# A change to a kernel

A Trainium2 kernel in raw Bass. Each change is traced through the code before it is run; then its result is given, and at the end why.

## The kernel

This version passes the check below. Parts that the changes do not touch are left out, as marked.

~~~python
from contextlib import ExitStack
import concourse.bass as bass
from concourse import mybir
P = 128
F32 = mybir.dt.float32
I32 = mybir.dt.int32
BF16 = mybir.dt.bfloat16
U32 = mybir.dt.uint32
ALU = mybir.AluOpType
ACT = mybir.ActivationFunctionType
AX = mybir.AxisListType
ONE_TAG = 0x40000000
DST_BITS = 13
# ... lines 14 to 19 stand in the diff
    E = src.shape[0]
    H, D, _ = W_heads.shape
    HD = H * D
    HID = W1.shape[1]
    NE = Wg.shape[1]
    NT = -(-N // P)
    LASTP = N - (NT - 1) * P
    KF = C // P
    KH = HD // P
    HR = HD + H
    HR2 = C + 4
    MC = HID // P
    EP = 125
    EC = E // EP
    SC = 1024
    PC = SC - EC
    FB = SC.bit_length() - 1
    GT = 2
    UG = 8
    NG = -(-((E + NT * (GT * P - 1)) // (GT * P)) // UG) * UG
    NTL = NG * GT
    US = UG * GT
    HV = H - 3
    SURPLUS = ((NT * P + P - 1) << DST_BITS) | PAD_DST | ONE_TAG
    assert EP * EC == E and P * PC >= NT * (GT * P - 1) and NTL <= SC and N <= NT * P < PAD_DST
# ... lines 45 to 47 left out
    BT = 4
    NB1 = -(-NT // BT)
    NB2 = -(-((N + NE * (P - 1)) // P) // BT)
    TT = NB2 * BT
    T_SURPLUS = (NE << DST_BITS) | PAD_DST | ONE_TAG
    assert P * TPC >= NE * (P - 1) and TT <= TC and NB2 % 2 == 0 and NB1 % 2 == 1
    XR = 2 * C + 2
    with ExitStack() as ctx:
        def sb(name, shape, dt=F32):
            return ctx.enter_context(nc.sbuf_tensor(name, shape, dt))
        def ps(name, shape, dt=F32):
            return ctx.enter_context(nc.psum_tensor(name, shape, dt))
        def sem(name):
            return ctx.enter_context(nc.semaphore(name))
        h1_dram = nc.dram_tensor("h1_rows", (NT * P, HR), F32, kind="Internal").ap()
        h2_dram = nc.dram_tensor("h2_rows", (NT * P, HR2), F32, kind="Internal").ap()
        tok_dram = nc.dram_tensor("token_rows", (NT * P, XR), F32, kind="Internal").ap()
        order_dram = nc.dram_tensor("token_order", (P * TC,), F32, kind="Internal").ap()
        WD0 = (NT + 1) * C
        arena = sb("arena", [P, max((NT + 1) * HD, WD0 + NE * MC * C)])
        xn = arena[:, 0:NT * C].rearrange("p (t f) -> p t f", t=NT)
        wraw = arena[:, NT * C:NT * C + KH * C].rearrange("p (c f) -> p c f", c=KH)
        wo0 = NT * C + KH * C
        woraw = arena[:, wo0:wo0 + KF * HD].rearrange("p (m f) -> p m f", m=KF)
        wd_sb = arena[:, WD0:WD0 + NE * MC * C]
        work = sb("work", [P, US * HR])
# ... lines 74 to 80 stand in the diff
        padwini = work[:, 3 * EC + 3 * PC:3 * EC + 4 * PC].bitcast(I32)
        def ring(n, width, depth=2):
# ... lines 83 to 102 stand in the diff
        iota = sb("iota", [P, P])
        iotai = work[:, 3 * EC + 4 * PC:3 * EC + 4 * PC + P].bitcast(I32)
        ones = sb("ones", [P, P])
        wT = sb("wT", [P, KF, HD + 2 * H])
        amat = sb("amat", [P, KH, 2 * H])
# ... lines 108 to 113 stand in the diff
        gcol = sb("gcol", [P, KH])
        becol = sb("becol", [P, KH])
        goutb, beoutb = wT[:, 0, 0:C], wT[:, 1, 0:C]
        stats = sb("stats", [P, NT, 6])
        mean = sb("mean", [P, NT])
        var = sb("var", [P, NT])
        rstd = sb("rstd", [P, NT])
        tmp = sb("tmp", [P, NT])
        xnT = work[:, 8 * HD:9 * HD].rearrange("p (s k q) -> p s k q", s=2, k=KF)
        hrow = ring(11 * HD, HR)
        hraw = ring(11 * HD + 2 * HR, HR)
        bias1 = work[:, 9 * HD:9 * HD + HR]
# ... lines 126 to 131 stand in the diff
        xT = [k[:, :].rearrange("p (k q) -> p k q", k=KF) for k in keys]
        cnt = sb("cnt", [P, NT])
        tot = sb("tot", [P, NT + 1])
        toti = sb("toti", [P, NT], I32)
        padf = sb("padf", [P, NT])
        padcum = sb("padcum", [P, NT])
        zeros = sb("zeros", [P, NT])
        sgn = sb("sgn", [P, 1])
        sgni = sb("sgni", [P, 1], I32)
        dst_idx = sb("dst_idx", [P, NTL], I32)
        src_lo = sb("src_lo", [P, NTL])
        win_i = sb("win_i", [P, NG], I32)
        win_pe = sb("win_pe", [P, NG // 4], I32)
        win_dve = sb("win_dve", [P, NG // 4], I32)
        staged = sb("staged", [P, 2, US // 2], I32)
# ... lines 147 to 149 left out
        s_rest = keys[0][:, 0:2 * (NT + 1) * H].rearrange("p (a n) -> p a n", a=2)
# ... lines 151 to 153 left out
        scaled = sb("scaled", [P, 2 * GT * HD])
        scaled1 = scaled[:, :].rearrange("p (s u f) -> p s u f", s=2, u=GT)
        scaled2 = scaled[:, 0:2 * GT * P].rearrange("p (s u f) -> p s u f", s=2, u=GT)
        w1_sb = scaled[:, :].rearrange("p (k f) -> p k f", k=KF)
        assert 2 * GT * HD == KF * HID
        b1c = sb("b1c", [P, MC])
        wg_sb = sb("wg_sb", [P, MC, NE])
        bg_sb = sb("bg_sb", [NE, 1])
# ... lines 162 to 167 stand in the diff
        picki = sb("picki", [P, NT], I32)
        tpadno = sb("tpadno", [P, TPC], I32)
        tpadnof = sb("tpadnof", [P, TPC])
# ... lines 171 to 176 stand in the diff
        st_from = sb("st_from", [P, 2, BT], I32)
        st_to = sb("st_to", [P, 2, BT], I32)
        orow = arena[:, 0:2 * BT * C].rearrange("p (s c) -> p s c", s=2 * BT)
        bd_sb = arena[0:1, 2 * BT * C:(2 * BT + NE) * C]
        big = ps("big", [P, 4, 512])
        tps = ps("tps", [P, 2, 512])
# ... lines 183 to 193 left out
        class Agg:
            def __init__(self, n):
                self.staged = sem(f"idx_staged{n}")
                self.got = [sem(f"got{n}_{c}") for c in range(US)]
# ... lines 198 to 206 left out
                self.mm = sem(f"agg_mm{n}")
                self.added = sem(f"added{n}")
        agg = [Agg(1), Agg(2)]
        sums, centred = sem("sums"), sem("centred")
        x1_scaled, x1t_mm, elu_act, elu_u, h2_mm, h2_ready = (sem("x1_scaled"), sem("x1t_mm"), sem("elu_act"),
# ... lines 212 to 218 stand in the diff
        xn2_ready, xn2T_mm, xn2T_ready = sem("xn2_ready"), sem("xn2T_mm"), sem("xn2T_ready")
        up_mm, up_ready, lg_mm, lg_ready = sem("up_mm"), sem("up_ready"), sem("lg_mm"), sem("lg_ready")
        tok_stored = [sem("tok_stored0"), sem("tok_stored1")]
        lexp_asked, lexp_done, prob_ready, prob_stored = (sem("lexp_asked"), sem("lexp_done"), sem("prob_ready"),
                                                          sem("prob_stored"))
# ... lines 224 to 227 left out
        xt2_mm, xt2_ready, up2_mm, up2_ready = sem("xt2_mm"), sem("xt2_ready"), sem("up2_mm"), sem("up2_ready")
        y_mm, o_ready, sto_done, out_done = sem("y_mm"), sem("o_ready"), sem("sto_done"), sem("out_done")
        def wait(eng, s, n):
            if not (isinstance(n, int) and n <= 0):
                eng.wait_ge(s, n)
        def pool_wait(s, n):
# ... lines 234 to 239 stand in the diff
            step(0, 0)
            step(1, 1)
            m = n // 2
            with eng.Fori(1, m) as i:
                step(2 * i, 0)
                step(2 * i + 1, 1)
            for t in range(2 * m, n + extra):
                step(t, t % 2)
# ... lines 248 to 255 left out
        def cols(t, width):
            return bass.ds(t * width, width)
# ... lines 258 to 273 left out
        gb_in, lgT_ready, lgt_mm = sem("gb_in"), sem("lgT_ready"), sem("lgt_mm")
        pool_gate, s_split = sem("pool_gate"), sem("s_split")
        br2_ready, y_batch, bd_in = sem("br2_ready"), sem("y_batch"), sem("bd_in")
# ... lines 277 to 290 left out
        def _(sp):
            sp.dma_start(srcdst[0:EP, 0, :], src.rearrange("(p c) -> p c", p=EP)).then_inc(edges_in, 16)
            sp.dma_start(srcdst[0:EP, 1, :], dst.rearrange("(p c) -> p c", p=EP)).then_inc(edges_in, 16)
            sp.wait_ge(zero_x, 2)
            sp.dma_start(xn[:, 0:NT - 1, :], x[0:(NT - 1) * P, :].rearrange("(t p) f -> p t f", p=P)).then_inc(x_in, 16)
            sp.dma_start(xn[0:LASTP, NT - 1, :], x[(NT - 1) * P:N, :]).then_inc(x_in, 16)
            sp.dma_start(wraw, W_heads.rearrange("h d f -> (h d) f").rearrange("(c p) f -> p c f", p=P)).then_inc(w_in, 16)
            sp.dma_start(woraw, W_out.rearrange("(m p) f -> p m f", p=P)).then_inc(w_in, 16)
            def column(to, v):
                sp.dma_start(to, v.rearrange("(c p) -> p c", p=P), allow_slow_non_contiguous=True).then_inc(w_in, 16)
# ... lines 301 to 315 left out
            def store1(t, j):
                wait(sp, biased, t + 1)
                sp.dma_start(h1_dram[cols(t, P), :], hrow[:, j, :]).then_inc(h_stored[j], 16)
            steps(sp, NT, 0, store1)
            for to, vec in ((goutb, g_out), (beoutb, beta_out)):
                sp.dma_start(to, vec.rearrange("(o n) -> o n", o=1).broadcast_to([P, C])).then_inc(gb_in, 16)
            def store2(t, j):
                wait(sp, h2_ready, t + 1)
                sp.dma_start(h2_dram[cols(t, P), :], hrow[:, j, 0:HR2]).then_inc(h2_stored[j], 16)
            steps(sp, NT, 0, store2)
            sp.wait_ge(h2_mm, NT)
            for e in range(NE):
                sp.dma_start(wd_sb[:, e * MC * C:(e + 1) * MC * C].rearrange("p (c f) -> p c f", c=MC),
# ... lines 329 to 353 stand in the diff
            sp.wait_ge(order_out, 16)
            sp.dma_start(tord[:, :].bitcast(F32), order_dram.rearrange("(c p) -> p c", p=P),
                         allow_slow_non_contiguous=True).then_inc(order_in, 16)
            sp.wait_ge(out_done, 16 * TT)
        @block.gpsimd
        def _(pool):
# ... lines 360 to 366 left out
            pool.iota(padno, pattern=[[1, PC]], base=0, channel_multiplier=PC).then_inc(consts, 1)
# ... lines 368 to 371 left out
            pool.memset(s_tab[:, NT * H:(NT + 1) * H], 0.0).then_inc(consts, 1)
            pool.memset(s_tab2[:, NT:NT + 1], 0.0).then_inc(consts, 1)
            pool.memset(hrow[:, :, :], 0.0).then_inc(consts, 1)
            def add_bias(t, j):
                pool_wait(h_ready, t + 1)
                if isinstance(t, int):
# ... lines 378 to 380 left out
                pool.tensor_tensor(hrow[:, j, 0:HR], hraw[:, j, :], bias1[:, 0:HR], ALU.add).then_inc(biased, 1)
            pool.wait_ge(bias_ready, 1)
            steps(pool, NT, 0, add_bias)
            def gathers(a, table, rows, width, used):
                def turn(i):
                    for half in range(2):
                        lo = half * (US // 2)
                        first = UG * i + half * (UG // 2)
                        pool_wait(used, first - UG // 2)
                        pool.tensor_copy(staged[:, half, :], dst_idx[:, bass.ds(US * i + lo, US // 2)]).then_inc(a.staged, 1)
                        pool_wait(a.staged, 2 * i + half + 1)
                        for c in range(lo, lo + US // 2):
                            pool.indirect_dma_start(rows[:, c, 0:width], None, table[:, :],
                                                    bass.IndirectOffsetOnAxis(ap=staged[:, half, c - lo:c - lo + 1].bitcast(U32),
# ... lines 395 to 400 left out
            pool.wait_ge(h_stored[1], 16 * (NT // 2))
            gathers(agg[0], h1_dram, got1, HR, agg[0].mm)
            pool.wait_ge(h2_stored[0], 16 * ((NT + 1) // 2))
            pool.wait_ge(h2_stored[1], 16 * (NT // 2))
            gathers(agg[1], h2_dram, got2, HR2, agg[1].mm)
# ... lines 406 to 413 stand in the diff
                    pool_wait(o_ready, BT * (b - 1))
                    pool.tensor_copy(st_from[:, j, :], tok_from[:, bass.ds(BT * b, BT)]).then_inc(st_done, 1)
                    pool_wait(st_done, b + 1)
                    for q in range(BT):
                        c = BT * j + q
                        pool.indirect_dma_start(tok[:, c, :], None, tok_dram[:, :],
                                                bass.IndirectOffsetOnAxis(ap=st_from[:, j, q:q + 1].bitcast(U32), axis=0)
                                                ).then_inc(tok_in[c], 16)
                if is_in(b - 1, NB2):
                    k = 1 - j
                    pool_wait(out_done, 16 * BT * (b - 1))
                    pool.tensor_copy(st_to[:, k, :], tok_to[:, bass.ds(BT * (b - 1), BT)]).then_inc(sto_done, 1)
                    pool_wait(sto_done, b)
                    for q in range(BT):
                        pool_wait(o_ready, BT * (b - 1) + q + 1)
                        pool_wait(out_done, 16 * (BT * (b - 1) + q))
                        pool.indirect_dma_start(out[:, :], bass.IndirectOffsetOnAxis(ap=st_to[:, k, q:q + 1].bitcast(U32), axis=0),
                                                orow[:, BT * k + q, :], None, bounds_check=N - 1, oob_is_err=False
                                                ).then_inc(out_done, 16)
            steps(pool, NB2, 1, tokens)
        @block.vector
        def _(v):
            def done(ins):
                chain[0] += 1
                return ins.then_inc(dve, 1)
            def settle():
                v.wait_ge(dve, chain[0])
            asked = [0]
            def inverse_root(var_, y, t_):
# ... lines 443 to 450 left out
                done(v.tensor_tensor(t_, y, y, ALU.mult))
                settle()
                done(v.tensor_tensor(t_, t_, var_, ALU.mult))
                settle()
                done(v.tensor_scalar(t_, t_, -0.5, 1.5, ALU.mult, ALU.add))
                settle()
                done(v.tensor_tensor(y, y, t_, ALU.mult))
                settle()
            def finish_stats():
                settle()
                done(v.tensor_tensor(mean[:, :], stats[:, :, 1], stats[:, :, 4], ALU.add))
                done(v.tensor_tensor(tmp[:, :], stats[:, :, 1], stats[:, :, 4], ALU.subtract))
                done(v.tensor_tensor(var[:, :], stats[:, :, 2], stats[:, :, 5], ALU.add))
                settle()
                done(v.tensor_scalar(mean[:, :], mean[:, :], 0.5, None, ALU.mult))
                done(v.tensor_tensor(tmp[:, :], tmp[:, :], tmp[:, :], ALU.mult))
                done(v.tensor_scalar(var[:, :], var[:, :], 1.0 / C, LN_EPS, ALU.mult, ALU.add))
                settle()
                done(v.scalar_tensor_tensor(var[:, :], tmp[:, :], 0.25, var[:, :], ALU.mult, ALU.add))
                inverse_root(var[:, :], rstd[:, :], tmp[:, :])
                v.sem_inc(rstd_done, 1)
            v.wait_ge(edges_in, 32)
            v.wait_ge(consts, 10)
            done(v.memset(zeros[:, :], 0.0))
# ... lines 475 to 489 stand in the diff
            v.wait_ge(x_in, 32)
            for t in range(NT):
                done(v.bn_stats(stats[:, t, :], xn[:, t, :]))
            finish_stats()
            for t in range(NT):
                v.tensor_scalar(xn[:, t, :], xn[:, t, :], mean[:, t:t + 1], rstd[:, t:t + 1],
                                ALU.subtract, ALU.mult).then_inc(xn_ready, 1)
            v.wait_ge(wt_mm, 2 * KH + 2)
            v.tensor_tensor(brow2[:, :], brow2[:, :], big[0:1, 3, 0:C + 2], ALU.subtract).then_inc(br2_ready, 1)
            counted = [0]
            def pad_keys(nw, unit, pno, pnof, pwin, pwini, to, tag, step_, offset):
# ... lines 501 to 505 left out
                done(v.tensor_tensor(padf[:, 0:nw], tot[:, 1:nw + 1], tot[:, 0:nw], ALU.subtract))
                settle()
                done(v.tensor_scalar(toti[:, 0:nw], padf[:, 0:nw], float(unit - 1), None, ALU.add))
                settle()
                sh = unit.bit_length() - 1
                done(v.tensor_scalar(toti[:, 0:nw], toti[:, 0:nw], sh, sh, ALU.logical_shift_right, ALU.logical_shift_left))
                settle()
                done(v.tensor_tensor(padf[:, 0:nw], toti[:, 0:nw], padf[:, 0:nw], ALU.subtract))
# ... lines 514 to 516 left out
                done(v.tensor_tensor_scan(padcum[:, 0:nw], padf[:, 0:nw], zeros[:, 0:nw], 0.0, ALU.add, ALU.add))
                for w in range(nw):
                    settle()
                    done(v.scalar_tensor_tensor(pwin, pnof, padcum[:, w:w + 1], pwin, ALU.is_ge, ALU.add))
                settle()
                done(v.tensor_scalar(pwini, pwin, float(step_), float(offset), ALU.mult, ALU.add))
# ... lines 523 to 624 left out
            def split_scores(tab, nh):
# ... lines 626 to 628 left out
                for k in range(3):
                    to = parts[:, :, k, :]
# ... lines 631 to 642 left out
            def aggregate(a, layer):
                nh, width, got, hr = (H, HD, got1, HR) if layer == 0 else (1, C, got2, HR2)
                windows = Windows(v, win_dve, -1)
                def step(g, j):
# ... lines 647 to 655 left out
                    if is_in(g + 2, NG):
# ... lines 657 to 663 left out
                        v.tensor_tensor(score[:, k % 4, :, 0:nh], big[:, 2 + k % 2, 0:GT * nh].rearrange("p (u h) -> p u h", u=GT),
                                        got[:, GT * k:GT * k + GT, width:width + nh], ALU.add).then_inc(a.score, 1)
                        wait(v, a.score, g + 3)
                        v.scalar_tensor_tensor(lrel[:, k % 4, :, 0:nh], score[:, k % 4, :, 0:nh], LEAK, score[:, k % 4, :, 0:nh],
                                               ALU.mult, ALU.max).then_inc(a.lrel, 1)
                    k = (j + 1) % UG
                    if is_in(g + 1, NG):
                        wait(v, a.exp, g + 2)
                        wait(v, a.mm, g)
                        if layer == 0:
                            for u in range(GT):
                                ins = v.tensor_tensor(
# ... lines 676 to 678 left out
                            ins.then_inc(a.scaled, 1)
                        else:
                            v.tensor_tensor(scaled2[:, k % 2, :, :], hot[:, k, :, :],
                                            ew[:, k % 4, :, 0:1].broadcast_to([P, GT, P]), ALU.mult).then_inc(a.scaled, 1)
                    if is_in(g - 1, NG):
# ... lines 684 to 686 left out
                        to = arena[:, bass.ds(w * width, width)]
                        v.tensor_tensor(to, to, big[:, (j + 1) % 2, 0:width], ALU.add).then_inc(a.added, 1)
# ... lines 689 to 691 left out
            def head_stats(t, j):
                for h in range(H):
                    ins = v.bn_stats(hstats[:, (t * H + h) * 6:(t * H + h + 1) * 6], arena[:, t * HD + h * D:t * HD + (h + 1) * D])
                ins.then_inc(sums, 1)
# ... lines 696 to 700 left out
            done(v.tensor_tensor(tmp1, hs[:, :, 1], hs[:, :, 4], ALU.subtract))
            done(v.tensor_tensor(var1, hs[:, :, 2], hs[:, :, 5], ALU.add))
            settle()
            done(v.tensor_scalar(mean1, mean1, 0.5, None, ALU.mult))
            done(v.tensor_tensor(tmp1, tmp1, tmp1, ALU.mult))
            done(v.tensor_scalar(var1, var1, 1.0 / D, LN_EPS, ALU.mult, ALU.add))
            settle()
            done(v.scalar_tensor_tensor(var1, tmp1, 0.25, var1, ALU.mult, ALU.add))
# ... lines 709 to 711 left out
            def x1_tile(t, j):
                if is_in(t, NT):
                    tile = arena[:, cols(t, HD)].rearrange("p (h d) -> p h d", h=H)
                    v.tensor_tensor(tile, tile, by_head(mean1[:, cols(t, H)]), ALU.subtract).then_inc(centred, 1)
                    wait(v, centred, t + 1)
                    wait(v, x1t_mm, t - 1)
                    v.tensor_tensor(x1s[:, j, :].rearrange("p (h d) -> p h d", h=H), tile, by_head(rstd1[:, cols(t, H)]),
                                    ALU.mult).then_inc(x1_scaled, 1)
                if is_in(t - 1, NT):
                    wait(v, elu_act, t)
                    wait(v, h2_mm, t - 2)
                    v.scalar_tensor_tensor(u1[:, 1 - j, :], ex1[:, 1 - j, :], 1.0, re1[:, 1 - j, :],
                                           ALU.min, ALU.add).then_inc(elu_u, 1)
            steps(v, NT, 1, x1_tile)
            v.wait_ge(x1t_mm, NT)
            done(v.memset(arena[:, 0:(NT + 1) * C], 0.0))
            settle()
            v.wait_ge(s2_ready, NT)
            split_scores(s_tab2[:, :], 1)
            aggregate(agg[1], 1)
            def stat2(t, j):
                v.bn_stats(stats[:, bass.ds(t, 1), :].rearrange("p o s -> p (o s)"), arena[:, cols(t, C)]).then_inc(sum_done, 1)
            steps(v, NT, 0, stat2)
# ... lines 735 to 781 stand in the diff
            done(v.tensor_reduce(lgmax[:, :], lg, AX.X, ALU.max))
            settle()
            done(v.tensor_tensor(lg, lg, each(lgmax[:, :]), ALU.subtract))
            settle()
            v.sem_inc(lexp_asked, 1)
            v.wait_ge(lexp_done, 1)
            done(v.tensor_reduce(prob[:, :], lgx, AX.X, ALU.add))
# ... lines 789 to 794 left out
            done(v.tensor_scalar(lgx, lg, 0.0, float(NE), ALU.is_lt, ALU.mult))
            settle()
            done(v.tensor_tensor(lgx, lgx, eiota[:, :].rearrange("p (o e) -> p o e", o=1).broadcast_to([P, NT, NE]), ALU.add))
            done(v.memset(pick[:, :], float(2 * NE)))
            settle()
            done(v.tensor_reduce(pick[:, 0:NT - 1], lgx[:, 0:NT - 1, :], AX.X, ALU.min))
            done(v.tensor_reduce(pick[0:LASTP, NT - 1:NT], lgx[0:LASTP, NT - 1:NT, :], AX.X, ALU.min))
            settle()
            for e in range(NE):
                done(v.tensor_scalar(tmp[:, :], pick[:, :], float(e), 0.0, ALU.is_le, ALU.add, accum_out=cnt_e[:, e:e + 1]))
                settle()
            v.sem_inc(cnt_ready, 1)
            done(v.memset(tkeys[0][:, 0:TC].bitcast(I32), T_SURPLUS))
# ... lines 808 to 811 left out
            done(v.tensor_tensor(tkeys[0][:, 0:NT - 1].bitcast(I32), picki[:, 0:NT - 1], tokno[:, 0:NT - 1], ALU.bitwise_or))
            done(v.tensor_tensor(tkeys[0][0:LASTP, NT - 1:NT].bitcast(I32), picki[0:LASTP, NT - 1:NT],
                                 tokno[0:LASTP, NT - 1:NT], ALU.bitwise_or))
# ... lines 815 to 828 left out
            def outputs(b, j):
                for q in range(BT):
# ... lines 831 to 834 left out
                    v.scalar_tensor_tensor(orow[:, c, :], keyps[:, q % 2, 0:C], tok[:, c, 2 * C:2 * C + 1], tok[:, c, 0:C],
                                           ALU.mult, ALU.add).then_inc(o_ready, 1)
            steps(v, NB2, 0, outputs)
        @block.scalar
        def _(act):
            act.dma_start(brow[:, 0:HD], b_heads.rearrange("h d -> (h d)").rearrange("(o n) -> o n", o=1)).then_inc(bh_in, 16)
            act.dma_start(brow2[:, 0:C], b_out.rearrange("(o n) -> o n", o=1)).then_inc(bh_in, 16)
            asked = [0]
            def root(y, v_):
                asked[0] += 1
                act.wait_ge(sqrt_asked, asked[0])
                act.activation(y, v_, ACT.Sqrt).then_inc(sqrt_done, 1)
# ... lines 847 to 851 left out
            for c in range(KH):
                act.wait_ge(wt_mm, KH + c + 1)
                act.activation(woT[:, c, 0:C], tps[:, c % 2, 0:C], ACT.Copy).then_inc(wt_ready, 1)
# ... lines 855 to 857 left out
            act.activation(brow[:, HD:HD + 2 * H], big[0:1, 2, 0:2 * H], ACT.Copy).then_inc(wt_ready, 1)
# ... lines 859 to 863 left out
            act.activation(bias1[:, HD:HR], big[:, 1, H:2 * H], ACT.Copy).then_inc(bias_ready, 1)
            act.activation(bias_s[:, :], big[:, 1, 0:H], ACT.Copy).then_inc(wt_ready, 2)
            def rows1(t, j):
# ... lines 867 to 870 left out
                act.activation(s_tab[:, cols(t, H)], big[:, 2 * j + 1, 0:H], ACT.Copy).then_inc(s_ready, 1)
                wait(act, biased, t - 1)
                act.activation(hraw[:, j, 0:HD], big[:, 2 * j, 0:HD], ACT.Copy)
                act.activation(hraw[:, j, HD:HR], big[:, 2 * j + 1, H:2 * H], ACT.Copy).then_inc(h_ready, 1)
            act.wait_ge(consts, 10)
            steps(act, NT, 0, rows1)
            def weights(a, layer):
                nh = H if layer == 0 else 1
                def step(g, j):
# ... lines 880 to 884 left out
                    if is_in(g + 2, NG):
# ... lines 886 to 888 left out
                        act.activation(ew[:, k, :, 0:nh], lrel[:, k, :, 0:nh], ACT.Exp, scale=-1.0).then_inc(a.exp, 1)
                    if layer == 0 and is_in(g + 1, NG):
# ... lines 891 to 893 left out
                        for u in range(GT):
                            for h in range(HV, H):
                                ins = act.activation(scaled1[:, k % 2, u, h * D:(h + 1) * D], got1[:, GT * k + u, h * D:(h + 1) * D],
                                                     ACT.Copy, scale=ew[:, k % 4, u, h:h + 1])
                        ins.then_inc(a.scaled_act, 1)
                group_steps(act, step)
            weights(agg[0], 0)
            root(rstd1, var1)
            def elu1(t, j):
                if is_in(t, NT):
                    wait(act, x1t_mm, t + 1)
                    wait(act, elu_u, t - 1)
                    for c in range(KH):
                        z = tps[:, j, c * P:(c + 1) * P]
                        act.activation(ex1[:, j, c * P:(c + 1) * P], z, ACT.Exp, bias=becol[:, c:c + 1], scale=gcol[:, c:c + 1])
                        ins = act.activation(re1[:, j, c * P:(c + 1) * P], z, ACT.Relu, bias=becol[:, c:c + 1], scale=gcol[:, c:c + 1])
                    ins.then_inc(elu_act, 1)
                if is_in(t - 2, NT):
                    wait(act, h2_mm, t - 1)
                    if isinstance(t, int):
# ... lines 914 to 916 left out
                    act.activation(s_tab2[:, cols(t - 2, 1)], big[:, j, C:C + 1], ACT.Copy).then_inc(s2_ready, 1)
# ... lines 918 to 921 left out
            for t in range(4):
                elu1(t, t % 2)
            with act.Fori(2, NT // 2) as i:
                elu1(2 * i, 0)
                elu1(2 * i + 1, 1)
# ... lines 927 to 960 stand in the diff
            pe.wait_ge(cnt_ready, 1)
            pe.matmul(keyps[:, 0, 0:NT], ones[0:EP, :], cnt[0:EP, :], start=True, stop=True).then_inc(cnt_mm, 1)
            pe.wait_ge(w_in, 16 * (2 + 7 + 2 * H + 2))
            for c in range(2 * KH):
                if c >= 2:
                    pe.wait_ge(wt_ready, c - 1)
                for k in range(KF):
                    raw = wraw[:, c, k * P:(k + 1) * P] if c < KH else woraw[:, k, (c - KH) * P:(c - KH + 1) * P]
                    last = pe.transpose(tps[:, c % 2, k * P:(k + 1) * P], raw, ident[:, :])
                last.then_inc(wt_mm, 1)
            for k in range(KF):
# ... lines 972 to 976 left out
            for c in range(KH):
                for m in range(KF):
                    pe.matmul(big[:, 0, 2 * c:2 * c + 2], woraw[:, m, c * P:(c + 1) * P], a2[:, m, :],
                              start=(m == 0), stop=(m == KF - 1))
            for m in range(KF):
                last = pe.matmul(big[0:1, 3, 0:2], bocol[:, m:m + 1], a2[:, m, :], start=(m == 0), stop=(m == KF - 1))
# ... lines 983 to 985 left out
            for c in range(KH):
                last = pe.matmul(big[0:1, 3, 0:C + 2], ones[:, 0:1], woT[:, c, :], start=(c == 0), stop=(c == KH - 1))
            last.then_inc(wt_mm, 1)
            pe.matmul(big[:, 0, 0:HD], ones[0:1, :], brow[:, 0:HD], start=True, stop=True)
            pe.matmul(big[:, 1, 0:2 * H], ones[0:1, :], brow[:, HD:HD + 2 * H], start=True, stop=True).then_inc(wt_mm, 1)
            def turn_x(t, j):
                wait(pe, xn_ready, t + 1)
                wait(pe, xt_ready, t - 1)
                for k in range(KF):
# ... lines 995 to 1019 left out
            def sums_of(a, layer):
# ... lines 1021 to 1023 left out
                def step(g, j):
# ... lines 1025 to 1032 left out
                    if is_in(g + 3, NG):
# ... lines 1034 to 1037 left out
                        for u in range(GT):
                            for part in range(3):
                                last = pe.matmul(big[:, 2 + k % 2, u * nh:(u + 1) * nh], hotT[:, k % 2, u, :],
                                                 tab[:, bass.ds(w * (3 * nh) + part * nh, nh)], start=(part == 0), stop=(part == 2))
                        last.then_inc(a.src_mm, 1)
                    if is_in(g, NG):
# ... lines 1044 to 1056 left out
            def h2(t, j):
                if is_in(t, NT):
                    wait(pe, x1_scaled, t + 1)
                    wait(pe, elu_act, t - 1)
                    for c in range(KH):
                        last = pe.transpose(tps[:, j, c * P:(c + 1) * P], x1s[:, j, c * P:(c + 1) * P], ident[:, :])
                    last.then_inc(x1t_mm, 1)
                if is_in(t - 1, NT):
                    k = 1 - j
                    wait(pe, elu_u, t)
                    wait(pe, h2_ready, t - 2)
                    for c in range(KH):
                        pe.matmul(big[:, k, 0:C + 2], u1[:, k, c * P:(c + 1) * P], woT[:, c, :], start=(c == 0), stop=False)
# ... lines 1070 to 1077 stand in the diff
                    wait(pe, t_ready, BT * b + q - 1)
                    for k in range(KF):
                        last = pe.transpose(tps[:, q % 2, k * P:(k + 1) * P], src_of(j, q)[:, k * P:(k + 1) * P], ident[:, :])
                    last.then_inc(t_mm, 1)
                wait(pe, t_ready, BT * b + nq)
                for c in range(MC):
                    wait(pe, u_ready, MC * b + c - 3)
                    for k in range(KF):
                        last = pe.matmul(big[:, c % 4, 0:nq * P], w1_sb[:, k, c * P:(c + 1) * P], xT[j][:, k, 0:nq * P],
                                         start=(k == 0), stop=(k == KF - 1))
                    last.then_inc(u_mm, 1)
            pe.wait_ge(w1_in, 16)
            def logit_batch(b, j):
                nq = last1(b)
                up(b, j, nq, lambda j, q: xn2[:, BT * j + q, :], lambda b, j, q: wait(pe, xn2_ready, BT * b + q + 1),
                   xn2T_mm, xn2T_ready, up_mm, up_ready)
                wait(pe, up_ready, MC * (b + 1))
                wait(pe, lgT_ready, b)
                for c in range(MC):
                    last = pe.matmul(keyps[0:NE, 0, 0:nq * P], wg_sb[:, c, :], hT[:, c, 0:nq * P],
                                     start=(c == 0), stop=(c == MC - 1))
                last.then_inc(lg_mm, 1)
            def logit_turn(b, j):
# ... lines 1101 to 1103 left out
                for q in range(last1(b)):
                    last = pe.transpose(keyps[:, 1, q * NE:(q + 1) * NE], lgT[0:NE, q * P:(q + 1) * P], ident[0:NE, 0:NE])
# ... lines 1106 to 1109 left out
            steps(pe, NB1, 0, logit_both)
            pe.wait_ge(cnt_ready, 2)
            pe.matmul(keyps[:, 0, 0:NE], ones[:, :], cnt_e[:, :], start=True, stop=True).then_inc(cnt_mm, 1)
# ... lines 1113 to 1119 left out
            pe.wait_ge(wd_in, 16 * NE)
            pe.wait_ge(order_dec, 1)
            pe.wait_ge(bd_in, 16)
            def expert_batch(b, j):
# ... lines 1124 to 1129 left out
                wait(pe, up2_ready, MC * (b + 1))
# ... lines 1131 to 1140 left out
                pe.sem_inc(y_batch, 1)
# ... lines 1142 to 1163 left out
~~~

## The check

Each version is built for the chip and then run in the instruction-level simulator with its race detector on. The run must end, and the outputs must be finite and agree with the reference within bounds. A version can fail by a data race, a semaphore race, a deadlock, NaN or inf, wrong values, a read of memory that it has not written, or a refusal by the build. The simulator fills memory that was never written with NaN and refuses most reads of bytes that still belong to an earlier tile.

## Change 1, to the kernel above

~~~diff
--- before.py
+++ after.py
@@ -14,6 +14,7 @@
 PAD_DST = (1 << DST_BITS) - 1
 LN_EPS = 1e-5
 LEAK = 0.2
+ROOT_SEED = 0x5f3759df
 def build(nc, x, src, dst, W_heads, b_heads, a_heads, g_heads, beta_heads, W_out, b_out, a_out, g_out, beta_out,
           W1, b1, Wg, bg, Wd, bd, out):
     N, C = x.shape
@@ -74,7 +75,8 @@
         got1 = work[:, :].rearrange("p (s r) -> p s r", s=US)
         got2 = work[:, 0:US * HR2].rearrange("p (s r) -> p s r", s=US)
         srcdst = work[:, 0:2 * EC].bitcast(I32).rearrange("p (a c) -> p a c", a=2)
-        srcf = work[:, 2 * EC:3 * EC]
+        src_win = work[:, 2 * EC:3 * EC]
+        src_winb = work[:, 3 * EC + 4 * PC + P:3 * EC + 4 * PC + P + EC // 2].bitcast(BF16)
         padno = work[:, 3 * EC:3 * EC + PC].bitcast(I32)
         padnof = work[:, 3 * EC + PC:3 * EC + 2 * PC]
         padwin = work[:, 3 * EC + 2 * PC:3 * EC + 3 * PC]
@@ -83,20 +85,14 @@
             return work[:, n:n + depth * width].rearrange("p (s w) -> p s w", s=depth)
         hstats = work[:, 10 * HD:10 * HD + NT * H * 6]
         assert 10 * HD + NT * H * 6 <= US * HR
+        x1s = ring(8 * HD, HD)
         ex1 = ring(2 * HD, HD)
         re1 = ring(4 * HD, HD)
         u1 = ring(6 * HD, HD)
-        x1s = ring(8 * HD, HD)
-        yb = ring(0, C)
-        zb = ring(2 * C, C)
-        ex2 = ring(4 * C, C)
-        re2 = ring(6 * C, C)
-        u2 = ring(8 * C, C)
-        xre = ring(10 * C, C)
         hT = work[:, 0:MC * BT * P].rearrange("p (c q) -> p c q", c=MC)
         tok = work[:, MC * BT * P:MC * BT * P + 2 * BT * XR].rearrange("p (s r) -> p s r", s=2 * BT)
-        xn2 = work[:, MC * BT * P:MC * BT * P + 2 * BT * C].rearrange("p (s r) -> p s r", s=2 * BT)
-        lg = work[:, MC * BT * P + 2 * BT * C:MC * BT * P + 2 * BT * C + NT * NE].rearrange("p (t e) -> p t e", t=NT)
+        xn2 = tok[:, :, C:2 * C]
+        assert MC * BT * P + 2 * BT * XR <= US * HR
         lgx = work[:, 0:NT * NE].rearrange("p (t e) -> p t e", t=NT)
         assert MC * BT * P + 2 * BT * XR <= US * HR and MC * BT * P + 2 * BT * C + NT * NE <= US * HR
         ident = sb("ident", [P, P])
@@ -108,6 +104,7 @@
         bcol = sb("bcol", [P, KH])
         brow = sb("brow", [1, HD + 2 * H])
         woT = sb("woT", [P, KH, C + 2])
+        xre = woT[:, :, :].rearrange("p k f -> p (k f)")[:, 0:BT * C].rearrange("p (q c) -> p q c", q=BT)
         a2 = sb("a2", [P, KF, 2])
         bocol = sb("bocol", [P, KF])
         brow2 = sb("brow2", [1, C + 2])
@@ -126,6 +123,7 @@
         bias_s = sb("bias_s", [P, H])
         s_tab = sb("s_tab", [P, (NT + 1) * H])
         s_tab2 = sb("s_tab2", [P, NT + 1])
+        lg = s_tab[:, 0:NT * NE].rearrange("p (t e) -> p t e", t=NT)
         keys = [sb("keys_a", [P, SC]), sb("keys_b", [P, SC])]
         var1, rstd1 = (keys[0][:, n * NT * H:(n + 1) * NT * H] for n in range(2))
         mean1, tmp1 = (keys[1][:, n * NT * H:(n + 1) * NT * H] for n in range(2))
@@ -162,6 +160,8 @@
         eiota = sb("eiota", [P, NE])
         lgmax = sb("lgmax", [P, NT])
         prob = sb("prob", [P, NT])
+        bst = sb("bst", [P, BT, 6])
+        bsm = sb("bsm", [P, 4, BT])
         pick = sb("pick", [P, NT])
         cnt_e = sb("cnt_e", [P, NE])
         tokno = sb("tokno", [P, NT], I32)
@@ -171,6 +171,7 @@
         tpadwin = sb("tpadwin", [P, TPC])
         tpadwini = sb("tpadwini", [P, TPC], I32)
         hotf = hot[:, :, :, :].rearrange("p a b c -> p (a b c)")
+        expz = hotf[:, 0:BT * C].rearrange("p (q c) -> p q c", q=BT)
         lgT = hotf[:, 8 * P:8 * P + BT * P]
         tkeys = [hotf[:, n * P:(n + 1) * P] for n in range(2)]
         tord, tok_to, tok_from, exp_i, exp_c, exp_b = (hotf[:, 2 * P + n * TC:2 * P + (n + 1) * TC].bitcast(I32) for n in range(6))
@@ -212,7 +213,7 @@
                                                               sem("elu_u"), sem("h2_mm"), sem("h2_ready"))
         s2_ready = sem("s2_ready")
         h2_stored = [sem("h2_stored0"), sem("h2_stored1")]
-        xre_in = [sem("xre_in0"), sem("xre_in1")]
+        xre_in, small, small_y, exp2_done = sem("xre_in"), sem("small"), sem("small_y"), sem("exp2_done")
         w1_in, wd_in, sum_done = sem("w1_in"), sem("wd_in"), sem("sum_done")
         y_norm, z_ready, elu2_act, u2_done, x2_done = (sem("y_norm"), sem("z_ready"), sem("elu2_act"),
                                                             sem("u2_done"), sem("x2_done"))
@@ -234,6 +235,8 @@
             wait(nc.gpsimd, s, n)
             if not isinstance(n, int):
                 nc.gpsimd.sem_inc(pool_gate, 1)
+        def last1(b):
+            return BT if not isinstance(b, int) or b < NB1 - 1 else NT - BT * (NB1 - 1)
         def is_in(t, n):
             return not isinstance(t, int) or 0 <= t < n
         def steps(eng, n, extra, step):
@@ -329,25 +332,27 @@
                              Wd[e].rearrange("(c p) f -> p c f", p=P)).then_inc(wd_in, 16)
             sp.wait_ge(agg[1].mm, NG)
             sp.dma_start(w1_sb, W1.rearrange("(k p) f -> p k f", p=P)).then_inc(w1_in, 16)
-            def reload(t, j):
-                wait(sp, x2_done, t - 1)
-                if isinstance(t, int) and t == NT - 1:
-                    sp.dma_start(xre[0:LASTP, j, :], x[(NT - 1) * P:N, :]).then_inc(xre_in[j], 16)
-                else:
-                    sp.dma_start(xre[:, j, :], x[cols(t, P), :]).then_inc(xre_in[j], 16)
-            steps(sp, NT, 0, reload)
-            def store_tok(b, j):
-                for q in range(BT if not isinstance(b, int) or b < NB1 - 1 else NT - BT * (NB1 - 1)):
-                    t = BT * b + q
-                    wait(sp, xn2_ready, t + 1)
-                    sp.dma_start(tok_dram[cols(t, P), 0:C], arena[:, cols(t, C)]).then_inc(tok_stored[j], 16)
-                    sp.dma_start(tok_dram[cols(t, P), C:2 * C], xn2[:, BT * j + q, :]).then_inc(tok_stored[j], 16)
-            steps(sp, NB1, 0, store_tok)
+            def node_batch(b, j):
+                if is_in(b, NB1):
+                    wait(sp, x2_done, b)
+                    if isinstance(b, int) and b == NB1 - 1:
+                        sp.dma_start(xre[0:LASTP, 0, :], x[(NT - 1) * P:N, :]).then_inc(xre_in, 16)
+                    else:
+                        sp.dma_start(xre,
+                                     x[bass.ds(b * BT * P, BT * P), :].rearrange("(q p) c -> p q c", p=P)).then_inc(xre_in, 16)
+                if is_in(b - 1, NB1):
+                    k = 1 - j
+                    nq = BT if not isinstance(b, int) or b - 1 < NB1 - 1 else NT - BT * (NB1 - 1)
+                    wait(sp, xn2_ready, BT * (b - 1) + nq)
+                    rows = tok_dram[bass.ds((b - 1) * BT * P, nq * P), :].rearrange("(q p) c -> p q c", p=P)
+                    sp.dma_start(rows[:, :, 0:2 * C], tok[:, BT * k:BT * k + nq, 0:2 * C]).then_inc(tok_stored[k], 16)
+            assert NT - BT * (NB1 - 1) == 1
+            steps(sp, NB1, 1, node_batch)
             sp.wait_ge(prob_ready, 1)
             sp.dma_start(tok_dram.rearrange("(t p) r -> p t r", p=P)[:, :, 2 * C:2 * C + 2],
                          prob2[:, :, :]).then_inc(prob_stored, 16)
-            sp.wait_ge(tok_stored[0], 32 * (NT - BT * (NB1 // 2)))
-            sp.wait_ge(tok_stored[1], 32 * BT * (NB1 // 2))
+            sp.wait_ge(tok_stored[0], 16 * (NB1 - NB1 // 2))
+            sp.wait_ge(tok_stored[1], 16 * (NB1 // 2))
             sp.dma_start(bd_sb, bd.rearrange("(o e) c -> o (e c)", o=1)).then_inc(bd_in, 16)
             sp.wait_ge(order_ready, 1)
             sp.dma_start(order_dram.rearrange("(p c) -> p c", p=P), tkeys[T_END][:, 0:TC]).then_inc(order_out, 16)
@@ -406,8 +411,8 @@
             pool.wait_ge(order_dec, 1)
             pool.wait_ge(prob_stored, 16)
             nb = -(-NB1 // 2)
-            pool.wait_ge(tok_stored[0], 32 * (NT - BT * (NB1 // 2)))
-            pool.wait_ge(tok_stored[1], 32 * BT * (NB1 // 2))
+            pool.wait_ge(tok_stored[0], 16 * (NB1 - NB1 // 2))
+            pool.wait_ge(tok_stored[1], 16 * (NB1 // 2))
             pool.wait_ge(lg_mm, NB1)
             def tokens(b, j):
                 if is_in(b, NB2):
@@ -475,15 +480,16 @@
             done(v.memset(keys[0][:, :].bitcast(I32), SURPLUS))
             done(v.tensor_copy(iota[:, :], iotai[:, :]))
             done(v.tensor_copy(eiota[:, :], iotai[:, 0:NE]))
-            done(v.tensor_copy(srcf[0:EP, :], srcdst[0:EP, 0, :]))
-            settle()
+            done(v.tensor_scalar(src_win[0:EP, :].bitcast(I32), srcdst[0:EP, 0, :], 7, None, ALU.logical_shift_right))
+            settle()
+            done(v.tensor_copy(src_winb[0:EP, :], src_win[0:EP, :].bitcast(I32)))
             ki = keys[0][0:EP, 0:EC].bitcast(I32)
             done(v.tensor_scalar(ki, srcdst[0:EP, 0, :], DST_BITS, ONE_TAG, ALU.logical_shift_left, ALU.bitwise_or))
             settle()
             done(v.tensor_tensor(ki, ki, srcdst[0:EP, 1, :], ALU.bitwise_or))
             for w in range(NT):
                 settle()
-                done(v.tensor_scalar(keys[1][0:EP, 0:EC], srcf[0:EP, :], float((w + 1) * P), 0.0, ALU.is_lt, ALU.add,
+                done(v.tensor_scalar(keys[1][0:EP, 0:EC // 2].bitcast(BF16), src_winb[0:EP, :], w + 0.5, 0.0, ALU.is_lt, ALU.add,
                                      accum_out=cnt[0:EP, w:w + 1]))
             settle()
             v.sem_inc(cnt_ready, 1)
@@ -735,47 +741,80 @@
             v.wait_ge(sum_done, NT)
             finish_stats()
             v.wait_ge(gb_in, 32)
-            def x2_tile(t, j):
-                if is_in(t, NT):
-                    v.scalar_tensor_tensor(yb[:, j, :], arena[:, cols(t, C)], mean[:, cols(t, 1)], goutb,
-                                           ALU.subtract, ALU.mult).then_inc(y_norm, 1)
-                    wait(v, y_norm, t + 1)
-                    wait(v, elu2_act, t - 1)
-                    v.scalar_tensor_tensor(zb[:, j, :], yb[:, j, :], rstd[:, cols(t, 1)], beoutb,
-                                           ALU.mult, ALU.add).then_inc(z_ready, 1)
-                if is_in(t - 1, NT):
-                    k = 1 - j
-                    wait(v, elu2_act, t)
-                    v.scalar_tensor_tensor(u2[:, k, :], ex2[:, k, :], 1.0, re2[:, k, :], ALU.min, ALU.add).then_inc(u2_done, 1)
-                    wait(v, u2_done, t)
-                    if isinstance(t, int):
-                        v.wait_ge(xre_in[k], 16 * ((t - 1) // 2 + 1))
+            NEWTON = 3
+            OPS = 9 + 4 * NEWTON
+            def batch(b, j):
+                if is_in(b, NB1):
+                    nq = last1(b)
+                    x2 = tok[:, BT * j:BT * j + nq, 0:C]
+                    if isinstance(b, int):
+                        wait(v, tok_stored[j], 16 * (b // 2))
                     else:
-                        v.wait_ge(xre_in[k], 8 * (t - 1 - k) + 16)
-                    tile = arena[:, cols(t - 1, C)]
-                    v.scalar_tensor_tensor(tile, u2[:, k, :], -1.0, xre[:, k, :], ALU.add, ALU.add).then_inc(x2_done, 1)
-                    wait(v, x2_done, t)
-                    v.bn_stats(stats[:, bass.ds(t - 1, 1), :].rearrange("p o s -> p (o s)"), tile).then_inc(sum_done, 1)
-            steps(v, NT, 1, x2_tile)
-            v.wait_ge(sum_done, 2 * NT)
-            finish_stats()
-            def logits(b, j):
-                if is_in(b, NB1):
-                    wait(v, tok_stored[j], 16 * BT * (b - j))
+                        v.wait_ge(tok_stored[j], 8 * (b - j))
                     wait(v, xn2T_mm, BT * (b - 1))
-                    for q in range(BT if not isinstance(b, int) or b < NB1 - 1 else NT - BT * (NB1 - 1)):
+                    for q in range(nq):
                         t = BT * b + q
-                        v.tensor_scalar(xn2[:, BT * j + q, :], arena[:, cols(t, C)], mean[:, cols(t, 1)], rstd[:, cols(t, 1)],
+                        v.scalar_tensor_tensor(x2[:, q, :], arena[:, cols(t, C)], mean[:, cols(t, 1)], goutb,
+                                               ALU.subtract, ALU.mult).then_inc(y_norm, 1)
+                    for q in range(nq):
+                        t = BT * b + q
+                        wait(v, y_norm, t + 1)
+                        ins = v.scalar_tensor_tensor(x2[:, q, :], x2[:, q, :], rstd[:, cols(t, 1)], beoutb,
+                                                     ALU.mult, ALU.add)
+                    ins.then_inc(z_ready, 1)
+                    wait(v, elu2_act, b + 1)
+                    v.scalar_tensor_tensor(x2, expz[:, 0:nq, :], 1.0, x2, ALU.min, ALU.add).then_inc(u2_done, 1)
+                    wait(v, u2_done, b + 1)
+                    wait(v, xre_in, 16 * (b + 1))
+                    v.scalar_tensor_tensor(x2, x2, -1.0, xre[:, 0:nq, :], ALU.add, ALU.add).then_inc(x2_done, 1)
+                    wait(v, x2_done, b + 1)
+                    n = [0]
+                    def small_op(ins):
+                        n[0] += 1
+                        ins.then_inc(small, 1)
+                    def small_settle():
+                        wait(v, small, OPS * b + n[0])
+                    for q in range(nq):
+                        ins = v.bn_stats(bst[:, q, :], x2[:, q, :])
+                    small_op(ins)
+                    small_settle()
+                    m, vr, y, w = (bsm[:, k, 0:nq] for k in range(4))
+                    small_op(v.tensor_tensor(m, bst[:, 0:nq, 1], bst[:, 0:nq, 4], ALU.add))
+                    small_op(v.tensor_tensor(w, bst[:, 0:nq, 1], bst[:, 0:nq, 4], ALU.subtract))
+                    small_op(v.tensor_tensor(vr, bst[:, 0:nq, 2], bst[:, 0:nq, 5], ALU.add))
+                    small_settle()
+                    small_op(v.tensor_scalar(m, m, 0.5, None, ALU.mult))
+                    small_op(v.scalar_tensor_tensor(w, w, 0.25, w, ALU.mult, ALU.mult))
+                    small_op(v.tensor_scalar(vr, vr, 1.0 / C, LN_EPS, ALU.mult, ALU.add))
+                    small_settle()
+                    small_op(v.tensor_tensor(vr, vr, w, ALU.add))
+                    small_settle()
+                    small_op(v.tensor_scalar(w.bitcast(I32), vr.bitcast(I32), 1, None, ALU.logical_shift_right))
+                    small_settle()
+                    v.tensor_scalar(y.bitcast(I32), w.bitcast(I32), -1.0, float(ROOT_SEED), ALU.mult, ALU.add).then_inc(small_y, 1)
+                    wait(v, small_y, b + 1)
+                    for _ in range(NEWTON):
+                        small_op(v.tensor_tensor(w, y, y, ALU.mult))
+                        small_settle()
+                        small_op(v.tensor_tensor(w, w, vr, ALU.mult))
+                        small_settle()
+                        small_op(v.tensor_scalar(w, w, -0.5, 1.5, ALU.mult, ALU.add))
+                        small_settle()
+                        small_op(v.tensor_tensor(y, y, w, ALU.mult))
+                        small_settle()
+                    assert n[0] == OPS
+                    for q in range(nq):
+                        v.tensor_scalar(xn2[:, BT * j + q, :], x2[:, q, :], bsm[:, 0, q:q + 1], bsm[:, 2, q:q + 1],
                                         ALU.subtract, ALU.mult).then_inc(xn2_ready, 1)
                 if is_in(b - 1, NB1):
+                    nq = BT if not isinstance(b, int) or b - 1 < NB1 - 1 else NT - BT * (NB1 - 1)
                     wait(v, lg_mm, b)
-                    nq = BT if not isinstance(b, int) or b - 1 < NB1 - 1 else NT - BT * (NB1 - 1)
                     wait(v, lgt_mm, b - 1)
                     v.tensor_scalar(lgT[0:NE, 0:nq * P], keyps[0:NE, 0, 0:nq * P], bg_sb[:, 0:1], None, ALU.add).then_inc(lgT_ready, 1)
                     flat = lg.rearrange("p t e -> p (t e)")
                     wait(v, lgt_mm, b)
                     v.tensor_copy(flat[:, bass.ds((b - 1) * BT * NE, nq * NE)], keyps[:, 1, 0:nq * NE]).then_inc(lg_ready, 1)
-            steps(v, NB1, 1, logits)
+            steps(v, NB1, 1, batch)
             v.wait_ge(lg_ready, NB1)
             def each(ap):
                 return ap.rearrange("p (t o) -> p t o", o=1).broadcast_to([P, NT, NE])
@@ -927,34 +966,36 @@
             for t in range(2 * (NT // 2), NT + 2):
                 elu1(t, t % 2)
             weights(agg[1], 1)
-            root(rstd[:, :], var[:, :])
-            def elu2(t, j):
-                wait(act, z_ready, t + 1)
-                wait(act, u2_done, t - 1)
-                act.activation(ex2[:, j, :], zb[:, j, :], ACT.Exp)
-                act.activation(re2[:, j, :], zb[:, j, :], ACT.Relu).then_inc(elu2_act, 1)
-            steps(act, NT, 0, elu2)
-            root(rstd[:, :], var[:, :])
-            def hidden(b, j, nq, t_mm, t_ready, u_mm, u_ready, used, to, x_used):
+            def elu2(b, j):
+                wait(act, z_ready, b + 1)
+                wait(act, u2_done, b)
+                x2 = tok[:, BT * j:BT * (j + 1), 0:C]
+                act.activation(expz[:, :, :], x2, ACT.Exp).then_inc(exp2_done, 1)
+                wait(act, exp2_done, b + 1)
+                act.activation(x2, x2, ACT.Relu).then_inc(elu2_act, 1)
+            def hidden(b, j, nq, t_mm, t_ready, u_mm, u_ready, used, x_used, between=None):
                 for q in range(nq):
                     wait(act, t_mm, BT * b + q + 1)
                     if q == 0:
                         wait(act, x_used, MC * (b - 1))
-                    act.activation(to(j)[:, :, q * P:(q + 1) * P], tps[:, q % 2, 0:KF * P].rearrange("p (k q) -> p k q", k=KF),
+                    act.activation(xT[j][:, :, q * P:(q + 1) * P], tps[:, q % 2, 0:KF * P].rearrange("p (k q) -> p k q", k=KF),
                                    ACT.Copy).then_inc(t_ready, 1)
                 wait(act, used, b)
                 for c in range(MC):
                     wait(act, u_mm, MC * b + c + 1)
                     act.activation(hT[:, c, 0:nq * P], big[:, c % 4, 0:nq * P], ACT.Gelu, bias=b1c[:, c:c + 1]).then_inc(u_ready, 1)
-            def last1(b):
-                return BT if not isinstance(b, int) or b < NB1 - 1 else NT - BT * (NB1 - 1)
-            steps(act, NB1, 0, lambda b, j: hidden(b, j, last1(b), xn2T_mm, xn2T_ready, up_mm, up_ready, lg_mm,
-                                                   lambda j: xT[j], up_mm))
+                    if between and c == 2:
+                        between()
+            def nodes(b, j):
+                hidden(b, j, last1(b), xn2T_mm, xn2T_ready, up_mm, up_ready, lg_mm, up_mm,
+                       (lambda: elu2(b + 1, 1 - j)) if is_in(b + 1, NB1) else None)
+            root(rstd[:, :], var[:, :])
+            elu2(0, 0)
+            steps(act, NB1, 0, nodes)
             act.wait_ge(lexp_asked, 1)
             act.activation(lgx, lg, ACT.Exp).then_inc(lexp_done, 1)
             act.wait_ge(prob_stored, 16)
-            steps(act, NB2, 0, lambda b, j: hidden(b, j, BT, xt2_mm, xt2_ready, up2_mm, up2_ready, y_batch,
-                                                   lambda j: xT[j], up2_mm))
+            steps(act, NB2, 0, lambda b, j: hidden(b, j, BT, xt2_mm, xt2_ready, up2_mm, up2_ready, y_batch, up2_mm))
         @block.tensor
         def _(pe):
             pe.wait_ge(consts, 10)
@@ -1070,8 +1111,6 @@
                     pe.matmul(big[:, k, 0:C + 2], ones[0:1, :], brow2[:, :], start=False, stop=True).then_inc(h2_mm, 1)
             steps(pe, NT, 1, h2)
             sums_of(agg[1], 1)
-            def last1(b):
-                return BT if not isinstance(b, int) or b < NB1 - 1 else NT - BT * (NB1 - 1)
             def up(b, j, nq, src_of, ready_of, t_mm, t_ready, u_mm, u_ready):
                 for q in range(nq):
                     ready_of(b, j, q)
~~~

### Trace

1. The hunks in order.
- `ROOT_SEED` constant is added.
- `srcf` becomes `src_win`; `src_winb` is a bf16 view in `work` past `iotai`.
- Rings `yb..xre` are removed, `x1s` is moved in the text, and `xn2` becomes `tok[:, :, C:2*C]`.
- `xre` moves into `woT`, and `lg` into `s_tab`.
- `bst` and `bsm` are new; `expz` is `hotf[:, 0:BT*C]`.
- Semaphores: `xre_in` is single; `small`, `small_y` and `exp2_done` are new.
- `last1` is hoisted.
- SP: `node_batch` replaces `reload` and `store_tok`, and the final counts change there and on Pool.
- Vector: window counting in bf16; `batch` replaces `x2_tile`, one `finish_stats` and `logits`.
- Scalar: `elu2` per batch, called inside `hidden`; one `root` fewer.
- PE: the local `last1` is removed.

2. Dimensions. `xT` splits SC=1024 as KF·BT·P, so KF=2 and C=256. `xnT` spans HD = 2·2·128 words, so HD=512 and KH=4. `2*GT*HD == KF*HID` gives HID=1024, MC=8. XR=514. The new assert needs NT = 4(NB1-1)+1, with NB1 odd. The old last-batch count already used this difference. NT=33 with NB1=9 serves as an example; N itself is not printed.

3. Window counting. Does `src>>7 < w+0.5` equal `src < (w+1)*128`? Both mean window ≤ w. NT·P < 8191 keeps windows below 64, exact in bf16. The shift writes `src_win` as int32, `settle()` follows, the copy makes `src_winb`, and two more settles precede the first count. The sum goes to `cnt`, which is F32, so the bf16 elementwise output holds only 0 or 1. `src_winb` ends at 3EC+4PC+128+EC/2 = 4224-EC/2, inside `work`, below `hrow` at 5632. It may touch `xnT` at 4096 if EC<256, but `xnT` needs `xn_ready`, incremented by Vector after counting. If EC were odd, the `EC // 2` slices would be one column short; EC is not printed, so this stays a small residue.

4. Does any slot overlap? `hT` is work[0:4096]. `tok` is 4096 to 4096+8·514=8208, and US·HR is 8192+16H, so it fits. `expz` is hotf[0:1024] and `lgT` starts at 8P=1024: disjoint. `woT` has 4·258=1032 words against 1024 for `xre`. `lg` needs NT·NE ≤ (NT+1)·H; the values of NE and H are not printed, so this holds if NE ≤ H. New SBUF is 96+64 bytes plus padding; no sum is needed.

5. Are the old contents dead? `woT` is last read by PE in `h2`, and SP issues the first `xre` load after `agg[1].mm` reaches NG, later in PE order. `s_tab` is split for layer 1, while layer 2 splits `s_tab2`. `hot` and `got2` are read by layer 2's aggregation, and Vector passes `sum_done` NT only after that; Scalar touches `expz` only after `z_ready`. The `h2` stores out of `hrow` finished before Pool gathered, by `h2_stored`. All closed.

6. SP loop. `steps(sp, NB1, 1, node_batch)` with NB1=9: 0, 1, Fori pairs 2..7, then 8 and 9. Load b waits `x2_done` ≥ b, incremented once per batch: batch 0 none, batch 4 waits 4, batch 8 waits 8. Vector waits `xre_in` 16(b+1). Load b+1 cannot be issued before x2_done b+1, which comes after that wait, so one DMA is in flight on `xre_in`. The largest dynamic load, b=7, ends at row 4096 = (NT-1)·P. Load 8 fills only LASTP rows of slot 0. Do the other partitions hold NaN? Load 7 filled slot 0 on all 128, so they are finite.

7. Stores. Batch b-1 goes from slots BT·k of `tok`, both halves in one DMA, after `xn2_ready` ≥ 4(b-1)+nq. At step 9, k=0, nq=1 and rows 4096..4223 go out. Vector batch b waits `tok_stored[j]` for 16·(b//2), or 8(b-j): b=4 gives 32 (batches 0 and 2), b=5 gives 32 (1 and 3). Only one DMA per semaphore is in flight. Final values are 16·5 and 16·4, matching `NB1 - NB1//2` and `NB1//2`. The Trainium skill requires the full count for landed data, and that is what is waited for.

8. Vector batch chain. The first loop increments `y_norm` per tile, and the second waits t+1 before reading. `z_ready` rides on the last instruction; the Trainium skill states Vector's queue is strict FIFO, and the increment fires at completion. Scalar writes `expz`, increments `exp2_done`, waits for it, then Relu overwrites x2. Vector forms min(exp,1)+relu, waits `u2_done`, adds -1 and x, waits `x2_done`, then takes stats. `expz` reuse in Scalar waits `u2_done` ≥ b. This equals the old formula.

9. Last batch. `elu2` covers all four slots although nq=1. Slots 1..3 hold batch NB1-3's x2. Could the Relu race with its store? Vector waited `tok_stored[0]` 16·4 before its z work, and `z_ready` orders Scalar after that. The values are finite; `expz` slots 1..3 are not read.

10. Small operations. Counts: stats 1, then 3 → 4, 3 → 7, 1 → 8, shift → 9, Newton 12 → 21; OPS = 9+12 = 21. Waits are 21b+n. `small_y` is incremented once per batch and waited for at b+1. Later readers of m, vr and y follow settles. The Vector skill page warns that a same-engine read-after-write of a `[P,1]` scalar is stale without a wait; here the last `small_settle` precedes the normalisation reading `bsm[:, 0]` and `bsm[:, 2]`.

11. Root seed. The int32 w goes through fp32, where integers are exact only to 2^24. At about 10^9 the rounding is tens of units in the bit pattern, negligible beside a 3.4% seed error. Newton gives about 1.7e-3, 5e-6, then fp32 level. vr includes LN_EPS, so it is positive, and the seed stays below 2^31. Variance (a+b)/C + 0.25·diff² matches `finish_stats`. Values hold.

12. Deadlock through `between`? Scalar in `hidden(b)` after c=2 waits for `z_ready` b+2. Vector batch b+1 before z needs the store of batch b-1 and `xn2T_mm` ≥ 4b, transposes of batches up to b-1; neither needs Scalar's remaining c=3..7 of batch b. Before it, Vector's step b tail waits `lg_mm` b, completed by `hidden(b-1)`, whose `between` needs only z of batch b, made earlier in step b. PE stalls at `u_ready` MC·b+c-3 and resumes later. `logit_both`'s body is left out; with the turn for b in its step, it needs `lgT_ready` b+1 from Vector step b+1's tail, reached after Scalar's `elu2(b+1)` and `lg_mm` b+1. No cycle. First trip: `root`, `elu2(0,0)`, then `nodes(0)`. Last trip: `is_in(NB1, NB1)` is false, so none.

13. WAR on `xn2`: `xn2T_mm` ≥ 4(b-1) covers PE's reads of batch b-2, and `tok_stored` covers the DMA. `arena` no longer receives x2; the printed later users read `tok`. `bd_sb` is loaded after both `tok_stored` waits, hence after Vector's arena reads.

14. Roots: one `finish_stats` and one `root` are removed together, so the asked counts agree. `hidden`'s new argument order matches both callers. The increment total of `sum_done` falls to NT, and the only printed wait after layer 2 is NT.

15. Weighing: no fault follows from the printed lines. The riskiest access is Scalar's in-place Relu over all four `tok` slots in the last batch, closed by Vector's `tok_stored[j]` wait before `z_ready`. Residues are an odd EC, NE > H, and a builder rule on the bf16 output with `accum_out`. The forecast is a pass.

Verdict before the run: it passes the check (chance of passing: 82 in 100).

### Result

The version passed the check.

## Why change 1 passed

A near version failed with a data race:

~~~text
RaceCondition: Single-core race (core 0)
READ(wT) without proper synchronization with prior op WRITE(wT) that updates xre_in to 16, but this READ only waited on xre_in >= 0. The prior op is SDMA packets on HWDGE queue of SP (qSPDynamicHW) engines 0,1,2,3,4,5,6,7,8,9,10,11,12,13,14,15 (#140 on engine 0).
Prior Instruction I-167 :  SP DMACopy out=[dt.float32@wT_set:[[1056, 128], [256, 4], [1, 256]]] in=[dt.float32@in_x_dram_set:[[256, 128], [32768, 4], [1, 256]]] queue=qSPDynamicHW mode=Copy oob_is_err=True cce_op=AluOpType.bypass single_packet=False ant_dge_precooked=True  update:S[xre_in]+=16
[cut]
~~~

From that version to this one:

~~~diff
--- before.py
+++ after.py
@@ -105,6 +105,5 @@
         brow = sb("brow", [1, HD + 2 * H])
         woT = sb("woT", [P, KH, C + 2])
-        xre = wT[:, :, :].rearrange("p k f -> p (k f)")[:, 0:BT * C].rearrange("p (q c) -> p q c", q=BT)
-        lg = woT[:, :, :].rearrange("p k f -> p (k f)")[:, 0:NT * NE].rearrange("p (t e) -> p t e", t=NT)
+        xre = woT[:, :, :].rearrange("p k f -> p (k f)")[:, 0:BT * C].rearrange("p (q c) -> p q c", q=BT)
         a2 = sb("a2", [P, KF, 2])
         bocol = sb("bocol", [P, KF])
@@ -125,4 +124,5 @@
         s_tab = sb("s_tab", [P, (NT + 1) * H])
         s_tab2 = sb("s_tab2", [P, NT + 1])
+        lg = s_tab[:, 0:NT * NE].rearrange("p (t e) -> p t e", t=NT)
         keys = [sb("keys_a", [P, SC]), sb("keys_b", [P, SC])]
         var1, rstd1 = (keys[0][:, n * NT * H:(n + 1) * NT * H] for n in range(2))
@@ -760,6 +760,7 @@
                         t = BT * b + q
                         wait(v, y_norm, t + 1)
-                        v.scalar_tensor_tensor(x2[:, q, :], x2[:, q, :], rstd[:, cols(t, 1)], beoutb,
-                                               ALU.mult, ALU.add).then_inc(z_ready, 1)
+                        ins = v.scalar_tensor_tensor(x2[:, q, :], x2[:, q, :], rstd[:, cols(t, 1)], beoutb,
+                                                     ALU.mult, ALU.add)
+                    ins.then_inc(z_ready, 1)
                     wait(v, elu2_act, b + 1)
                     v.scalar_tensor_tensor(x2, expz[:, 0:nq, :], 1.0, x2, ALU.min, ALU.add).then_inc(u2_done, 1)
@@ -967,8 +968,8 @@
             weights(agg[1], 1)
             def elu2(b, j):
-                wait(act, z_ready, BT * b + last1(b))
+                wait(act, z_ready, b + 1)
                 wait(act, u2_done, b)
-                x2 = tok[:, BT * j:BT * j + last1(b), 0:C]
-                act.activation(expz[:, 0:last1(b), :], x2, ACT.Exp).then_inc(exp2_done, 1)
+                x2 = tok[:, BT * j:BT * (j + 1), 0:C]
+                act.activation(expz[:, :, :], x2, ACT.Exp).then_inc(exp2_done, 1)
                 wait(act, exp2_done, b + 1)
                 act.activation(x2, x2, ACT.Relu).then_inc(elu2_act, 1)
~~~

The place that could most easily have broken is where `xre` lives. The first reload waits on no batch (`wait(sp, x2_done, b)` is empty at b=0), so SP writes it once `agg[1].mm` reaches NG. The bytes must already be dead.

Here they are in `woT`, last read by PE in `h2` before the second `sums_of`. Its 4·258=1032 words hold BT·C=1024.

The near version put `xre` in words 0 to 1023 of `wT`, where `goutb, beoutb = wT[:, 0, 0:C], wT[:, 1, 0:C]` are still live. The message's row of 1056 words gives HD+2H=528, so the two occupy words 0 to 255 and 528 to 783, both inside `xre`.

The message names the write (I-167, a [4, 256] pattern into `wT`) and a read that had waited only for `xre_in >= 0`. Likely that read is the first `scalar_tensor_tensor` with `goutb`, issued before `wait(v, xre_in, 16 * (b + 1))`.

The rule, from the message and the code: a DMA's write needs an ordering with every read of the same bytes, under any name. The wait on `xre_in` orders only what follows it. Later batches would also multiply by x rows instead of `g_out` (not run).

On a chip. No chip run of this version is shown, and a pass in the simulator leaves that open.

The trace in hindsight. The forecast was right. Step 5 decided it: `woT` is dead before the first `xre` load. The trace never checked `goutb` and `beoutb`, the neighbours that the near version overwrote, and named the Relu in `tok` as the riskiest access instead; step 9 closes that one soundly. Recounted: 21 small operations, `tok` ending at 8208, `tok_stored` at 80 and 64 for its example NB1=9. The message gives H=8, so `work` has 8320 words. The pass settles for this input the doubts on odd EC, on `lg` fitting `s_tab`, and on the bf16 output with `accum_out`. Step 12 rests partly on the left-out `logit_both` body.

To carry over. When a DMA destination is moved onto an existing buffer, list every view of the same bytes under other names and find the last read of the old contents through each; the first, unguarded load must come after all of them.
